# A change to a kernel

A Trainium2 kernel in Tile for eight cores. Each change is traced through the code before it is run; then its result is given, and at the end why.

## The inputs

From the reference program:

~~~python
kernel_name = 'mk_sandwich_d1_jaxref_r8_cc53a6'
~~~

The reference program's inputs, by name, type and shape, before any split over the cores:

~~~text
L0_attn_x: bfloat16 [1, 1024, 256]
L0_attn_w_norm: bfloat16 [256]
L0_attn_W_in: bfloat16 [1552, 256]
L0_attn_w_conv: bfloat16 [512, 1, 4]
L0_attn_dt_bias: bfloat16 [16]
L0_attn_A_log: bfloat16 [16]
L0_attn_W_h2i: bfloat16 [512, 16]
L0_attn_W_out: bfloat16 [256, 512]
L0_ffn_gate_w: bfloat16 [64, 256]
L0_ffn_e_bias: bfloat16 [64]
L0_ffn_w1: bfloat16 [64, 128, 256]
L0_ffn_w2: bfloat16 [64, 256, 128]
L0_ffn_shared_up_w: bfloat16 [512, 256]
L0_ffn_shared_down_w: bfloat16 [256, 512]
~~~

## The kernel

This version passes the check below.

~~~python
import concourse.bass as bass
from concourse import mybir
AF = mybir.ActivationFunctionType
ALU = mybir.AluOpType
ET = mybir.EngineType
BF = mybir.dt.bfloat16
F32 = mybir.dt.float32
F32R = mybir.dt.float32r
F16 = mybir.dt.float16
G8 = [list(range(8))]
CORES = ("core_a", "core_b", "hbm")
E1 = 1e-5
E2 = 1.1920929e-07
def input_shard_spec():
    return {
        "L0_attn_x": (None, CORES, None),
        "L0_ffn_w1": (CORES, None, None),
        "L0_ffn_w2": (CORES, None, None),
    }
def kernel(tc, ins, outs):
    nc = tc.nc
    V, S, P, T = nc.vector, nc.scalar, nc.gpsimd, nc.tensor
    a = {k.replace("L0_attn_", "").replace("L0_ffn_", ""): v for k, v in ins.items()}
    out = outs[0]
    with tc.sbuf_pool(name="sb", bufs=1) as sb, tc.psum_pool(name="pp", bufs=1) as pp, tc.tile_pool(name="dr", bufs=1, space=bass.MemoryType.DRAM) as dr, \
            tc.manual_schedule(engines={ET.Activation, ET.DVE, ET.PE, ET.SP, ET.Pool}):
        def t(name, shape, dt=F32):
            return sb.tile(shape, dt, name=name, tag=name)
        def bank(tag, shape, dt=F32):
            bank.n += 1
            return pp.tile(shape, dt, name=f"p{bank.n}", tag=tag)
        bank.n = 0
        tpn = [0]
        def tpbank(shape=(128, 8, 128)):
            tpn[0] ^= 1
            return bank(f"tp{tpn[0]}", list(shape), BF)
        def evS(d, s):
            S.copy(d, s)
        def evV(d, s):
            V.tensor_copy(d, s)
        def gather(dst, src, shared=None, **kw):
            with tc.collective(replica_groups=G8, shared_outs=[(shared if shared is not None else dst)], sems=1) as cc:
                (recv,) = cc.sems
                inc = cc.remote_dma_broadcast_einops(dst, src, remote_sem=recv, **kw)
                cc.wait_inc(recv, inc, acquire=[(shared if shared is not None else dst)])
        AG = dict(repeat="R p f -> S p R f")
        A2A = dict(rearrange="R p S f -> S p R f")
        xt = t("xt", [128, 256], BF)
        nc.sync.dma_start(out=xt[:], in_=a["x"][0, :, :])
        wdt = t("wdt", [16, 256], BF)
        S.dma_start(out=wdt[:], in_=a["W_in"][1024:1040, :])
        wnb = t("wnb", [128, 2], BF)
        S.dma_start(out=wnb[:], in_=a["w_norm"][:].rearrange("(k p) -> p k", p=128))
        S.preload_act_table_set("natural_log_exp_and_others")
        dcol = t("dcol", [16, 2], BF)
        S.dma_start(out=dcol[:, 0:1], in_=a["dt_bias"][:].unsqueeze(1))
        wxi = t("wxi", [128, 4, 256], BF)
        nc.sync.dma_start(out=wxi[:], in_=a["W_in"][512:1024, :].rearrange("(k p) d -> p k d", p=128))
        wbc = t("wbc", [128, 4, 256], BF)
        nc.sync.dma_start(out=wbc[:], in_=a["W_in"][1040:1552, :].rearrange("(k p) d -> p k d", p=128))
        wz = t("wz", [128, 4, 256], BF)
        nc.sync.dma_start(out=wz[:], in_=a["W_in"][0:512, :].rearrange("(k p) d -> p k d", p=128))
        wh = t("wh", [128, 4, 16], BF)
        nc.sync.dma_start(out=wh[:], in_=a["W_h2i"].rearrange("(k p) h -> p k h", p=128))
        wo = t("wo", [128, 2, 512], BF)
        nc.sync.dma_start(out=wo[:], in_=a["W_out"].rearrange("(k p) i -> p k i", p=128))
        pid = V.partition_id()
        identb = t("identb", [128, 128], BF)
        P.memset(identb[:], 1.0)
        P.affine_select(identb[:], identb[:], pattern=[[-1, 128]], compare_op=ALU.is_equal, fill=0.0, base=0, channel_multiplier=1)
        identf = t("identf", [128, 128])
        P.memset(identf[:], 1.0)
        cb = t("cb", [128, 3])
        P.memset(cb[:, 0:1], E1)
        P.memset(cb[:, 1:2], E1 * E2)
        P.memset(cb[:, 2:3], 1.0)
        hr = t("hr", [128, 9, 6], F16)
        P.memset(hr[:], 0.0)
        P.affine_select(identf[:], identf[:], pattern=[[-1, 128]], compare_op=ALU.is_equal, fill=0.0, base=0, channel_multiplier=1)
        wcb = t("wcb", [128, 4, 4], BF)
        P.dma_start(out=wcb[:], in_=a["w_conv"].rearrange("(k p) o t -> p k (o t)", p=128))
        rep = t("rep", [16, 2, 8, 16], BF)
        P.memset(rep[:], 1.0)
        P.affine_select(rep[:], rep[:], pattern=[[-8, 2], [-1, 8], [0, 16]], compare_op=ALU.is_equal, fill=0.0, base=0, channel_multiplier=1)
        dg = t("dg", [128, 4, 4, 128], BF)
        def diag(m0, m1):
            v = dg[:, m0:m1].rearrange("p m j f -> p (m j) f")
            P.affine_select(v, wcb[:, m0:m1, :].rearrange("p m j -> p (m j)").unsqueeze(2).broadcast_to([128, 4 * (m1 - m0), 128]),
                            pattern=[[0, 4 * (m1 - m0)], [-1, 128]], compare_op=ALU.is_equal, fill=0.0, base=0, channel_multiplier=1)
        def stats(src, nm):
            st = t("st" + nm, [128, 6])
            mv = t("mv" + nm, [128, 2])
            V.bn_stats(st[:], src)
            V.bn_aggr(mv[:], st[:])
            return mv
        def rsq(mv, nm, scale=1.0, bias=None):
            l = t("ln" + nm, [128, 1])
            r = t("rs" + nm, [128, 1])
            S.activation(l[:], mv[:, 1:2], AF.Ln, bias=cb[:, 0:1] if bias is None else bias, scale=scale)
            S.activation(r[:], l[:], AF.Exp, scale=-0.5)
            return r
        mv0 = stats(xt[:], "0")
        s0 = rsq(mv0, "0", scale=1.0 + E2, bias=cb[:, 1:2])
        r1 = rsq(mv0, "r1")
        S.dma_start(out=dcol[:, 1:2], in_=a["A_log"][:].unsqueeze(1))
        def transposes(chunks, ps=None):
            ps = tpbank() if ps is None else ps
            for i, c in enumerate(chunks):
                T.transpose(ps[:, i, :], c, identb[:])
            return ps
        def transpose_set(dst, chunks, evac):
            ps = transposes(chunks)
            evac(dst, ps[:])
        def warm(n, w=4):
            tpn[0] ^= 1
            ps = bank(f"tp{tpn[0]}", [128, w, 128])
            for i in range(n):
                T.matmul(ps[:], lhsT=identb[:], rhs=identb[:].unsqueeze(1).broadcast_to([128, w, 128]), start=True, stop=True)
        warm(4)
        psd = tpbank((128, 2, 16))
        for k in range(2):
            T.transpose(psd[:, k, :], wdt[:, k * 128:(k + 1) * 128], identb[0:16, 0:16])
        wdtT = t("wdtT", [128, 2, 16, 16], BF)
        V.tensor_copy(wdtT[:], psd[:].unsqueeze(3).broadcast_to([128, 2, 16, 16]))
        warm(2)
        xs = t("xs", [128, 256])
        V.tensor_scalar(xs[:], xt[:], mv0[:, 0:1], s0[:], op0=ALU.subtract, op1=ALU.mult)
        wn = t("wn", [128, 2])
        V.tensor_copy(wn[:], wnb[:])
        wxiT = t("wxiT", [128, 2, 4, 128], BF)
        pwx = tpbank()
        for c in range(4):
            T.transpose(pwx[:, c, :], wxi[:, c, 0:128], identb[:])
        pxT = [bank("b5", [128, 128]), bank("b1", [128, 128])]
        xnT = t("xnT", [128, 2, 131], F16)
        xnL = t("xnL", [128, 2, 128], F16)
        for k in range(2):
            T.transpose(pxT[k][:], xs[:, k * 128:(k + 1) * 128], identf[:])
        for c in range(4):
            T.transpose(pwx[:, 4 + c, :], wxi[:, c, 128:256], identb[:])
        S.activation(xnT[:, 0, 3:131], pxT[0][:], AF.Copy, scale=wn[:, 0:1])
        V.tensor_scalar(xnT[:, 1, 3:131], pxT[1][:], wn[:, 1:2], None, op0=ALU.mult)
        hs = t("hs", [128, 2, 3], F16)
        V.tensor_copy(hs[:], xnT[:, :, 128:131])
        gather(hr[:, 1:9, :], hs[:].rearrange("p a b -> p (a b)"), shared=hr[:], **AG)
        su = t("su", [128, 4, 256], BF)
        w1 = t("w1", [128, 8, 256], BF)
        w2 = t("w2", [128, 8, 2, 128], BF)
        sd = t("sd", [128, 2, 512], BF)
        for w in (w1, su, sd):
            P.memset(w[0:1, 0, 0:2], 0.0)
        P.memset(w2[0:1, 0, 0, 0:2], 0.0)
        V.tensor_copy(wxiT[:].rearrange("p k c f -> p (k c) f"), pwx[:])
        for k in (1, 0):
            V.scalar_tensor_tensor(xnL[:, k, :], pxT[k][:], wn[:, k:k + 1], xnT[:, k, 3:131], op0=ALU.mult, op1=ALU.subtract)
        diag(0, 2)
        diag(2, 4)
        hp = t("hp", [128, 2, 9])
        P.memset(hp[:], 0.0)
        zer = t("zer", [128, 128])
        P.memset(zer[:], 0.0)
        gw = t("gw", [64, 256], BF)
        nc.sync.dma_start(out=gw[:], in_=a["gate_w"][:, :])
        eb = t("eb", [128, 64], BF)
        nc.sync.dma_start(out=eb[:], in_=a["e_bias"][:].unsqueeze(0).broadcast_to([128, 64]))
        nc.sync.dma_start(out=w1[:], in_=a["w1"].rearrange("e i d -> i e d"))
        nc.sync.dma_start(out=su[:], in_=a["shared_up_w"].rearrange("(k p) d -> p k d", p=128))
        nc.sync.dma_start(out=sd[:], in_=a["shared_down_w"].rearrange("(k p) i -> p k i", p=128))
        nc.sync.dma_start(out=w2[:], in_=a["w2"].rearrange("e (p k) i -> p e k i", k=2))
        pdt = bank("b0", [128, 2, 128])
        for m in range(2):
            T.matmul(pdt[:, m, :], lhsT=rep[:, m].rearrange("p h n -> p (h n)"), rhs=dcol[:, 0:1].broadcast_to([16, 128]), start=True, stop=False)
            for k in range(2):
                T.matmul(pdt[:, m, :], lhsT=wdtT[:, k, m * 8:(m + 1) * 8, :].rearrange("p h n -> p (h n)"), rhs=xnT[:, k, 3:131], start=False, stop=(k == 1))
        pxi = [bank("b3", [128, 2, 131]), bank("b4", [128, 2, 131])]
        for m in range(4):
            for k in range(2):
                T.matmul(pxi[m // 2][:, m % 2, 3:131], lhsT=wxiT[:, k, m, :], rhs=xnT[:, k, 3:131], start=(k == 0), stop=(k == 1))
        ab = t("ab", [128, 2, 128])
        ee = t("ee", [128, 2, 128])
        ll = t("ll", [128, 2, 128])
        sp = t("sp", [128, 2, 128])
        eA = t("eA", [128, 2])
        nA = t("nA", [128, 2])
        for k in range(2):
            S.activation(ab[:, k, :], pdt[:, k, :], AF.Abs)
        for k in range(2):
            S.activation(ee[:, k, :], ab[:, k, :], AF.Exp, scale=-1.0)
        for k in range(2):
            S.activation(ll[:, k, :], ee[:, k, :], AF.Ln, bias=cb[:, 2:3])
        warm(3, 2)
        pA = bank("b2", [128, 2])
        for k in range(2):
            T.matmul(pA[:, k:k + 1], lhsT=rep[:, k].rearrange("p h n -> p (h n)"), rhs=dcol[:, 1:2], start=True, stop=True)
        V.tensor_copy(xnT[:, :, 0:3], hr[:, bass.ds(pid, 1), :].rearrange("p o (a b) -> p (o a) b", b=3))
        for m in range(4):
            for k in range(2):
                T.matmul(pxi[m // 2][:, m % 2, 0:3], lhsT=wxiT[:, k, m, :], rhs=xnT[:, k, 0:3], start=(k == 0), stop=(k == 1))
        xib = t("xib", [128, 4, 131], F16)
        S.activation(eA[:], pA[:], AF.Exp)
        V.scalar_tensor_tensor(sp[:, 0, :], pdt[:, 0, :], 0.0, ll[:, 0, :], op0=ALU.max, op1=ALU.add)
        V.tensor_scalar(nA[:], eA[:], -1.0, None, op0=ALU.mult)
        V.scalar_tensor_tensor(sp[:, 1, :], pdt[:, 1, :], 0.0, ll[:, 1, :], op0=ALU.max, op1=ALU.add)
        V.tensor_copy(xib[:, 0:2, :], pxi[0][:])
        V.tensor_copy(xib[:, 2:4, :], pxi[1][:])
        wbcT = t("wbcT", [128, 2, 4, 128], BF)
        transpose_set(wbcT[:].rearrange("p k c f -> p (k c) f"),
                      [wbc[:, c, k * 128:(k + 1) * 128] for k in range(2) for c in range(4)], evV)
        HP = t("HP", [128, 4, 128])
        dA = t("dA", [128, 2, 128])
        for k in range(2):
            S.activation(dA[:, k, :], sp[:, k, :], AF.Exp, scale=nA[:, k:k + 1])
        S.preload_act_table_set("silu_and_others")
        def proj(dst, wT):
            i = 0
            for l in range(2):
                for k in range(2):
                    T.matmul(dst, lhsT=wT(k), rhs=(xnL[:, k, :] if l else xnT[:, k, 3:131]), start=(i == 0), stop=(i == 3))
                    i += 1
        mm = t("mm", [128, 2, 128], BF)
        P.memset(mm[:], 1.0 / 32)
        for j in range(2):
            v = mm[:, j, :].rearrange("p (h n) -> p h n", n=16)
            P.affine_select(v, v, pattern=[[-32, 8], [0, 16]], compare_op=ALU.is_ge, fill=0.0, base=128 * j, channel_multiplier=1)
            P.affine_select(v, v, pattern=[[32, 8], [0, 16]], compare_op=ALU.is_ge, fill=0.0, base=31 - 128 * j, channel_multiplier=-1)
        whx = t("whx", [128, 4, 16, 16], BF)
        P.tensor_copy(whx[:], wh[:].unsqueeze(3).broadcast_to([128, 4, 16, 16]))
        warm(2, 2)
        pcv = [bank("b5", [128, 2, 128]), bank("b1", [128, 2, 128])]
        for m in range(4):
            for j in range(4):
                T.matmul(pcv[m // 2][:, m % 2, :], lhsT=dg[:, m, j, :], rhs=xib[:, m, j:j + 128], start=(j == 0), stop=(j == 3))
        sx = t("sx", [128, 4, 128], F16)
        for k in range(2):
            S.activation(sx[:, 2 * k:2 * k + 2, :], pcv[k][:], AF.Silu)
        pB = bank("b2", [128, 2, 128])
        for m in range(2):
            proj(pB[:, m, :], lambda k: wbcT[:, k, m, :])
        tB = t("tB", [128, 2, 128])
        for k in range(2):
            V.tensor_tensor_scan(HP[:, k, :], dA[:, k, :], zer[:], 1.0, op0=ALU.mult, op1=ALU.add)
        V.tensor_tensor(tB[:], sp[:], pB[:], op=ALU.mult)
        wzT = t("wzT", [128, 2, 4, 128], BF)
        pwz = transposes([wz[:, c, k * 128:(k + 1) * 128] for k in range(2) for c in range(4)])
        S.copy(wzT[:].rearrange("p k c f -> p (k c) f"), pwz[:])
        pxm = [bank("b4", [128, 128]), bank("b0", [128, 128])]
        u = t("u", [128, 2, 128])
        for k in range(2):
            for j in range(2):
                T.matmul(pxm[k][:], lhsT=mm[:, j, :], rhs=sx[:, 2 * k + j, :], start=(j == 0), stop=(j == 1))
            V.tensor_tensor(u[:, k, :], tB[:, k, :], pxm[k][:], op=ALU.mult)
        for k in range(2):
            V.tensor_tensor_scan(HP[:, 2 + k, :], dA[:, k, :], u[:, k, :], 0.0, op0=ALU.mult, op1=ALU.add)
        pl = t("pl", [128, 4])
        V.tensor_copy(pl[:], HP[:, :, 127])
        R = t("R", [128, 8, 4])
        gather(R[:], pl[:], **AG)
        ones = t("ones", [128, 128], BF)
        P.memset(ones[:], 1.0)
        tri = t("tri", [128, 128], BF)
        P.affine_select(tri[:], ones[:], pattern=[[1, 128]], compare_op=ALU.is_gt, fill=0.0, base=0, channel_multiplier=-1)
        iot = t("iot", [128, 4, 64, 2], BF)
        P.iota(iot[:], pattern=[[0, 4], [1, 64], [0, 2]], base=-64, channel_multiplier=0, allow_small_or_imprecise_dtypes=True)
        hz = t("hz", [128, 4, 258], BF)
        P.memset(hz[:], 0.0)
        whT = t("whT", [128, 2, 4, 128], F32R)
        transpose_set(whT[:].rearrange("p k c f -> p (k c) f"),
                      [whx[:, c, 8 * k:8 * k + 8, :].rearrange("p h n -> p (h n)") for k in range(2) for c in range(4)], evS)
        pC = bank("b5", [128, 2, 128])
        for m in range(2):
            proj(pC[:, m, :], lambda k: wbcT[:, k, 2 + m, :])
        gst = t("gst", [64, 6])
        V.bn_stats(gst[:], gw[:])
        gmv = t("gmv", [64, 2])
        V.bn_aggr(gmv[:], gst[:])
        xl = t("xl", [128, 256])
        V.tensor_scalar(xl[:], xt[:], mv0[:, 0:1], r1[:], op0=ALU.subtract, op1=ALU.mult)
        hc0 = t("hc0", [128, 2, 128])
        V.tensor_tensor(hc0[:], HP[:, 2:4, :], pC[:], op=ALU.mult)
        CC = t("CC", [128, 2, 128])
        V.tensor_tensor(CC[:], HP[:, 0:2, :], pC[:], op=ALU.mult)
        woT = t("woT", [128, 4, 2, 128], F32R)
        transpose_set(woT[:].rearrange("p c k f -> p (c k) f"),
                      [wo[:, k, c * 128:(c + 1) * 128] for c in range(4) for k in range(2)], evS)
        pz = bank("b3", [128, 4, 128])
        for m in range(4):
            proj(pz[:, m, :], lambda k: wzT[:, k, m, :])
        sz = t("sz", [128, 4, 128])
        S.activation(sz[:], pz[:], AF.Silu)
        S.preload_act_table_set("natural_log_exp_and_others")
        gcf = t("gcf", [64, 256])
        P.tensor_scalar(gcf[:], gw[:], gmv[:, 0:1], -1.0, op0=ALU.subtract, op1=ALU.mult)
        po = bank("b4", [128, 256])
        T.matmul(po[:], lhsT=identf[:], rhs=xl[:], start=True, stop=False)
        for k in range(2):
            V.tensor_tensor_scan(hp[:, k, 1:9], R[:, :, k], R[:, :, 2 + k], 0.0, op0=ALU.mult, op1=ALU.add)
        hin = t("hin", [128, 2])
        V.tensor_copy(hin[:], hp[:, :, bass.ds(pid, 1)].rearrange("p k o -> p (k o)"))
        hc = t("hc", [128, 2, 128], F32R)
        for k in range(2):
            V.scalar_tensor_tensor(hc[:, k, :], CC[:, k, :], hin[:, k:k + 1], hc0[:, k, :], op0=ALU.mult, op1=ALU.add)
        ebm = t("ebm", [128, 1])
        V.tensor_reduce(ebm[:], eb[:], axis=mybir.AxisListType.X, op=ALU.min)
        ebp = t("ebp", [128, 64])
        V.tensor_scalar(ebp[:], eb[:], ebm[:], 2.0 ** -10, op0=ALU.subtract, op1=ALU.add)
        pyi = [bank("b1", [128, 2, 128]), bank("b0", [128, 2, 128])]
        yg = t("yg", [128, 4, 128], F32R)
        for m in range(4):
            for k in range(2):
                T.matmul(pyi[m // 2][:, m % 2, :], lhsT=whT[:, k, m, :], rhs=hc[:, k, :], start=(k == 0), stop=(k == 1))
        w1T = t("w1T", [128, 2, 8, 128], BF)
        transpose_set(w1T[:, 0, :, :], [w1[:, e, 0:128] for e in range(8)], evS)
        for i in range(2):
            V.tensor_tensor(yg[:, 2 * i:2 * i + 2, :], pyi[i][:], sz[:, 2 * i:2 * i + 2, :], op=ALU.mult)
        for m in range(4):
            T.matmul(po[:], lhsT=yg[:, m, :], rhs=woT[:, m, :, :].rearrange("p k f -> p (k f)"), start=False, stop=(m == 3))
        pm2 = t("pm2", [128, 2])
        V.tensor_reduce(pm2[:], identf[:].rearrange("p (s e) -> p e s", e=2), axis=mybir.AxisListType.X, op=ALU.add)
        mv1 = stats(po[:], "1")
        q1 = rsq(mv1, "1")
        transpose_set(w1T[:, 1, :, :], [w1[:, e, 128:256] for e in range(8)], evS)
        x2p = t("x2p", [128, 256])
        V.scalar_tensor_tensor(x2p[:], po[:], q1[:], xt[:], op0=ALU.mult, op1=ALU.add)
        psg = bank("b2", [128, 2, 64])
        for k in range(2):
            T.transpose(psg[:, k, :], gcf[:, k * 128:(k + 1) * 128], identf[0:64, 0:64])
        gT = t("gT", [128, 2, 64], F32R)
        S.copy(gT[:], psg[:])
        warm(1)
        px2 = bank("b1", [128, 2, 128])
        for k in range(2):
            T.transpose(px2[:, k, :], x2p[:, k * 128:(k + 1) * 128], identf[:])
        mv2 = stats(x2p[:], "2")
        x2T = t("x2T", [128, 2, 128], F32R)
        V.tensor_copy(x2T[:], px2[:])
        q2 = rsq(mv2, "2")
        plg = bank("b3", [128, 64])
        for k in range(2):
            T.matmul(plg[:], lhsT=x2T[:, k, :], rhs=gT[:, k, :], start=(k == 0), stop=(k == 1))
        xn2b = t("xn2b", [128, 256], BF)
        V.tensor_scalar(xn2b[:], x2p[:], mv2[:, 0:1], q2[:], op0=ALU.subtract, op1=ALU.mult)
        xr = t("xr", [128, 8, 256], BF)
        gather(xr[:], xn2b[:], **AG)
        warm(2)
        en = t("en", [128, 64])
        S.activation(en[:], plg[:], AF.Exp, scale=q2[:])
        sco = t("sco", [128, 64])
        S.activation(sco[:], en[:], AF.Ln, bias=cb[:, 2:3])
        S.activation(sco[:], sco[:], AF.Exp, scale=-1.0)
        sc = t("sc", [128, 8, 8])
        V.tensor_tensor(sc[:].rearrange("p g e -> p (g e)"), sco[:], ebp[:], op=ALU.add)
        g8 = t("g8", [128, 8, 8])
        for g in range(8):
            V.max(g8[:, g, :], sc[:, g, :])
        gs = t("gs", [128, 8])
        V.tensor_tensor(gs[:], g8[:, :, 0], g8[:, :, 1], op=ALU.add)
        gtop = t("gtop", [128, 8])
        V.max(gtop[:], gs[:])
        mk = t("mk", [128, 8, 8])
        V.scalar_tensor_tensor(mk[:], gs[:].unsqueeze(2).broadcast_to([128, 8, 8]), gtop[:, 3:4], sc[:], op0=ALU.is_ge, op1=ALU.mult)
        etop = t("etop", [128, 8])
        mkf = mk[:].rearrange("p g e -> p (g e)")
        V.max(etop[:], mkf)
        Mv = t("Mv", [128, 8, 8], BF)
        V.tensor_scalar(Mv[:], mk[:], etop[:, 5:6], None, op0=ALU.is_ge)
        M = t("M", [128, 8, 8], BF)
        gather(M[:], Mv[:], **A2A)
        wsel = t("wsel", [128, 64])
        wsum = t("wsum", [128, 1])
        V.scalar_tensor_tensor(wsel[:], mkf, etop[:, 5:6], sco[:], op0=ALU.is_ge, op1=ALU.mult, accum_out=wsum[:])
        wden = t("wden", [128, 1])
        V.tensor_scalar(wden[:], wsum[:], 1e-20, 0.4, op0=ALU.add, op1=ALU.mult)
        wr = t("wr", [128, 1])
        V.reciprocal(wr[:], wden[:])
        gv = t("gv", [128, 8, 8], BF)
        V.tensor_scalar(gv[:].rearrange("p g e -> p (g e)"), wsel[:], wr[:], None, op0=ALU.mult)
        gr = t("gr", [128, 8, 8], BF)
        gather(gr[:], gv[:], **A2A)
        suT = t("suT", [128, 2, 4, 128], BF)
        transpose_set(suT[:].rearrange("p k c f -> p (k c) f"),
                      [su[:, c, k * 128:(k + 1) * 128] for k in range(2) for c in range(4)], evS)
        sdT = t("sdT", [128, 4, 2, 128], BF)
        transpose_set(sdT[:].rearrange("p c k f -> p (c k) f"),
                      [sd[:, k, c * 128:(c + 1) * 128] for c in range(4) for k in range(2)], evS)
        psl = bank("b5", [128, 2], BF)
        T.transpose(psl[:, 0:1], iot[0:1, 0, :, :].rearrange("p s e -> p (s e)"), identb[0:1, 0:1])
        scol = t("scol", [128, 1])
        S.copy(scol[:], psl[:, 0:1])
        psx = bank("b1", [128, 2, 128], BF)
        for k in range(2):
            T.transpose(psx[:, k, :], xn2b[:, k * 128:(k + 1) * 128], identb[:])
        xhT = t("xhT", [128, 2, 128], BF)
        S.copy(xhT[:], psx[:])
        w2T = t("w2T", [128, 8, 256], BF)
        for hf in range(2):
            transpose_set(w2T[:, 4 * hf:4 * hf + 4, :].rearrange("p e (f k) -> p e k f", k=2),
                          [w2[:, e, k, :] for e in range(4 * hf, 4 * hf + 4) for k in range(2)],
                          lambda d, p_: S.copy(d, p_.rearrange("p (e k) f -> p e k f", k=2)))
        phs = bank("b2", [128, 4, 128])
        for m in range(4):
            for k in range(2):
                T.matmul(phs[:, m, :], lhsT=suT[:, k, m, :], rhs=xhT[:, k, :], start=(k == 0), stop=(k == 1))
        ppos = bank("b1", [128, 8, 8])
        T.matmul(ppos[:], lhsT=tri[:], rhs=M[:], start=True, stop=False)
        for i in range(7):
            T.matmul(ppos[:, i + 1:8, :], lhsT=ones[:], rhs=M[:, i:i + 1, :].broadcast_to([128, 7 - i, 8]), start=False, stop=(i == 6))
        pmv = t("pmv", [128, 8, 8], BF)
        V.scalar_tensor_tensor(pmv[:], M[:], -64.0, ppos[:], op0=ALU.mult, op1=ALU.add)
        pT = tpbank((64, 128))
        T.transpose(pT[:], pmv[:].rearrange("p j e -> p (j e)"), identb[:])
        pmT = t("pmT", [64, 128], BF)
        S.copy(pmT[:], pT[:])
        pmD = dr.tile([8, 8, 128], BF, name="pmD", tag="pmD")
        nc.sync.dma_start(out=pmD[:].rearrange("e j t -> j e t"), in_=pmT[:])
        B = t("B", [128, 4, 1024], BF)
        OHT = t("OHT", [128, 4, 1024], BF)
        def bload(eng, e, t0, t1):
            eng.dma_start(out=B[e:128:2, :, t0:t1],
                          in_=pmD[:].rearrange("(c e) j t -> e c (j t)", e=2)[e, :, t0:t1].unsqueeze(0).broadcast_to([64, 4, t1 - t0]))
        bload(nc.sync, 0, 0, 256)
        bload(nc.sync, 0, 256, 512)
        bload(nc.sync, 0, 512, 1024)
        bload(nc.sync, 1, 512, 1024)
        hsr = t("hsr", [128, 4, 128], BF)
        S.activation(hsr[:], phs[:], AF.Relu)
        hsq = t("hsq", [128, 4, 128], BF)
        S.activation(hsq[:], hsr[:], AF.Square)
        OH = [[t(f"OH{h}{j}", [128, 2, 64, 2], BF) for j in range(8)] for h in range(2)]
        pxd = [[bank("b3", [128, 256]), bank("b4", [128, 256])], [bank("b5", [128, 256]), bank("b0", [128, 256])]]
        xd = [t(f"xd{h}", [128, 2, 2, 64, 2], BF) for h in range(2)]
        def oh(h, j):
            V.tensor_tensor(OH[h][j][:], iot[:, 2 * h:2 * h + 2], pmv[:, j, 4 * h:4 * h + 4].rearrange("p (c e) -> p c e", e=2).unsqueeze(2).broadcast_to([128, 2, 64, 2]), op=ALU.is_equal)
        def gat(h, j):
            for k in range(2):
                T.matmul(pxd[h][k][:], lhsT=xr[:, j, k * 128:(k + 1) * 128], rhs=OH[h][j][:].rearrange("p c s e -> p (c s e)"), start=(j == 0), stop=(j == 7))
        def xdv(h, k):
            return xd[h][:, k].rearrange("p c s e -> p (c s e)")
        def iseq(q):
            V.tensor_scalar(OHT[:, :, 256 * q:256 * q + 256], B[:, :, 256 * q:256 * q + 256], scol[:], None, op0=ALU.is_equal)
        pup0 = bank("b2", [128, 4, 64])
        pup = [pup0[:, 0:2], pup0[:, 2:4], bank("b3", [128, 2, 64])[:], bank("tp0", [128, 2, 64])[:]]
        def up(h):
            for e in range(4):
                for k in range(2):
                    T.matmul(pup[2 * h + e // 2][:, e % 2, :], lhsT=w1T[:, k, 4 * h + e, :], rhs=xd[h][:, k, e // 2, :, e % 2], start=(k == 0), stop=(k == 1))
        hr1 = t("hr1", [128, 8, 64], BF)
        hr1v = hr1[:].rearrange("p (c e) s -> p c e s", e=2)
        hzv = hz[:].rearrange("p c (e x) -> p c e x", e=2)[:, :, :, 0:128].rearrange("p c e (s t) -> p c e s t", t=2)[:, :, :, :, 0]
        pg = bank("b1", [128, 4, 2])
        def pgs(c):
            h, cc_ = c // 2, c % 2
            for j in range(8):
                T.matmul(pg[:, c, :], lhsT=OH[h][j][:].rearrange("p c s e -> p c (s e)")[:, cc_, :], rhs=gr[:, j, 2 * c:2 * c + 2], start=(j == 0), stop=(j == 7))
        pyd = [bank(b, [128, 256]) for b in ("b4", "b2", "b5", "b0")]
        def down(c):
            for e in range(2):
                T.matmul(pyd[c][:], lhsT=hz[:, c, 128 * e:128 * e + 128], rhs=w2T[:, 2 * c + e, :], start=(e == 0), stop=(e == 1))
        yd = t("yd", [128, 4, 256], BF)
        gsm = t("gsm", [128, 4, 2])
        gsl = t("gsl", [128, 4])
        for j in range(8):
            oh(0, j)
            gat(0, j)
        for k in range(2):
            S.copy(xdv(0, k), pxd[0][k][:])
        bload(P, 1, 0, 256)
        bload(P, 1, 256, 512)
        for j in range(8):
            oh(1, j)
            gat(1, j)
            if j == 3:
                up(0)
        S.activation(hr1[:, 0:4, :], pup0[:], AF.Relu)
        V.tensor_tensor(hzv[:, 0:2], hr1v[:, 0:2], hr1v[:, 0:2], op=ALU.mult)
        S.copy(xdv(1, 0), pxd[1][0][:])
        V.tensor_copy(xdv(1, 1), pxd[1][1][:])
        iseq(0)
        for c in range(3):
            pgs(c)
        up(1)
        pgs(3)
        for c in (2, 3):
            S.activation(hr1[:, 2 * c:2 * c + 2, :], pup[c], AF.Relu)
        V.tensor_tensor(gsm[:], pg[:], pm2[:].unsqueeze(1).broadcast_to([128, 4, 2]), op=ALU.mult)
        V.tensor_tensor(gsl[:], gsm[:, :, 0], gsm[:, :, 1], op=ALU.add)
        for c in (2, 3):
            V.tensor_tensor(hzv[:, c], hr1v[:, c], hr1v[:, c], op=ALU.mult)
        DS = (0, 128, 208, 256)
        NP = 3
        dw = [DS[h + 1] - DS[h] for h in range(NP)]
        part = [t(f"part{h}", [128, 8, dw[h]], BF) for h in range(NP)]
        rr = [t(f"rr{h}", [128, 8, dw[h]], BF) for h in range(NP)]
        def sct(dst, h, j, c):
            T.matmul(dst, lhsT=OHT[:, c, 128 * j:128 * j + 128], rhs=yd[:, c, DS[h]:DS[h + 1]], start=(c == 0), stop=(c == 3))
        for c in range(4):
            down(c)
        for c in (0, 1, 3):
            S.activation(yd[:, c, :], pyd[c][:], AF.Copy, scale=gsl[:, c:c + 1])
        iseq(1)
        V.tensor_scalar(yd[:, 2, :], pyd[2][:], gsl[:, 2:3], None, op0=ALU.mult)
        pe = [bank(b, [128, dw[0]]) for b in ("b1", "b3", "tp1", "tp0")]
        for c0 in (0, 2):
            for j in range(4):
                for c in (c0, c0 + 1):
                    sct(pe[j][:], 0, j, c)
        iseq(2)
        iseq(3)
        for j in range(4):
            (evV if j % 2 else evS)(part[0][:, j, :], pe[j][:])
        tags = iter(("b4", "b2", "b5", "b0", "b1", "b3", "tp0", "tp1", "b4"))
        for h, groups in enumerate((((4, 6), (6, 7), (7, 8)), ((0, 4), (4, 7), (7, 8)), ((0, 4), (4, 7), (7, 8)))):
            for g, (j0, j1) in enumerate(groups):
                po2 = bank(next(tags), [128, j1 - j0, dw[h]])
                for j in range(j0, j1):
                    for c in range(4):
                        sct(po2[:, j - j0, :], h, j, c)
                (evV if g % 2 else evS)(part[h][:, j0:j1, :], po2[:])
        with tc.collective(replica_groups=G8, shared_outs=[r[:] for r in rr], sems=NP) as cc:
            rs = cc.sems
            incs = [cc.remote_dma_broadcast_einops(rr[h][:], part[h][:], remote_sem=rs[h], **A2A) for h in range(NP)]
            for h in range(NP):
                cc.wait_inc(rs[h], incs[h], acquire=[rr[h][:]])
        mr = t("mr", [128, 1])
        V.tensor_tensor(mr[:], mv1[:, 0:1], q1[:], op=ALU.mult)
        x2 = t("x2", [128, 256])
        V.tensor_scalar(x2[:], x2p[:], mr[:], None, op0=ALU.subtract)
        st3 = t("st3", [128, NP, 6])
        pacc = [bank(b, [128, w]) for b, w in zip(("b2", "b5", "b0"), dw)]
        sdf = sdT[:].rearrange("p c k f -> p c (k f)")
        for h in range(NP):
            for m in range(4):
                T.matmul(pacc[h][:], lhsT=hsq[:, m, :], rhs=sdf[:, m, DS[h]:DS[h + 1]], start=(m == 0), stop=False)
        for h in range(NP):
            for j in range(8):
                T.matmul(pacc[h][:], lhsT=identb[:], rhs=rr[h][:, j, :], start=False, stop=(j == 7))
            V.bn_stats(st3[:, h, :], pacc[h][:])
        mv3 = t("mv3", [128, 2])
        V.bn_aggr(mv3[:], st3[:].rearrange("p h s -> p (h s)"))
        q3 = rsq(mv3, "3")
        fl = t("fl", [128, 256])
        fo = t("fo", [128, 256], BF)
        for h in range(NP):
            V.tensor_scalar(fl[:, DS[h]:DS[h + 1]], pacc[h][:], mv3[:, 0:1], None, op0=ALU.subtract)
        V.scalar_tensor_tensor(fo[:], fl[:], q3[:], x2[:], op0=ALU.mult, op1=ALU.add)
        fin = t("fin", [128, 8, 256], BF)
        FS = (0, 32, 72, 108, 128)
        fv = [fin[FS[i]:FS[i + 1]] for i in range(4)]
        with tc.collective(replica_groups=G8, shared_outs=fv, sems=4) as cc:
            fs = cc.sems
            inc = [cc.remote_dma_broadcast_einops(fv[i], fo[FS[i]:FS[i + 1], :], remote_sem=fs[i], **AG) for i in range(4)]
            for i in range(4):
                cc.wait_inc(fs[i], inc[i], acquire=[fv[i]])
        ov = out[0].rearrange("(r p) f -> p r f", p=128)
        for i in range(4):
            (S if i % 2 else nc.sync).dma_start(out=ov[FS[i]:FS[i + 1]], in_=fv[i])
~~~

## The check

Each version is built for the chip and then run in the instruction-level simulator with its race detector on. The run must end, and the outputs must be finite and agree with the reference within bounds. A version can fail by a data race, a semaphore race, a deadlock, NaN or inf, wrong values, a read of memory that it has not written, or a refusal by the build. The simulator fills memory that was never written with NaN and refuses most reads of bytes that still belong to an earlier tile. Tile gives a tile its slot at its first write; tiles of one tag take their slots in the order in which the code first writes them, while other ready work may be reordered; a deadlock over slots is found when the kernel is built.

## Change 1, to the kernel above

~~~diff
--- before.py
+++ after.py
@@ -446,11 +446,11 @@
         hr1 = t("hr1", [128, 8, 64], BF)
         hr1v = hr1[:].rearrange("p (c e) s -> p c e s", e=2)
         hzv = hz[:].rearrange("p c (e x) -> p c e x", e=2)[:, :, :, 0:128].rearrange("p c e (s t) -> p c e s t", t=2)[:, :, :, :, 0]
-        pg = bank("b1", [128, 4, 2])
+        pg = [bank("b1", [128, 2, 2]), bank("tp1", [128, 2, 2])]
         def pgs(c):
             h, cc_ = c // 2, c % 2
             for j in range(8):
-                T.matmul(pg[:, c, :], lhsT=OH[h][j][:].rearrange("p c s e -> p c (s e)")[:, cc_, :], rhs=gr[:, j, 2 * c:2 * c + 2], start=(j == 0), stop=(j == 7))
+                T.matmul(pg[h][:, cc_, :], lhsT=OH[h][j][:].rearrange("p c s e -> p c (s e)")[:, cc_, :], rhs=gr[:, j, 2 * c:2 * c + 2], start=(j == 0), stop=(j == 7))
         pyd = [bank(b, [128, 256]) for b in ("b4", "b2", "b5", "b0")]
         def down(c):
             for e in range(2):
@@ -458,6 +458,9 @@
         yd = t("yd", [128, 4, 256], BF)
         gsm = t("gsm", [128, 4, 2])
         gsl = t("gsl", [128, 4])
+        def gsum(h):
+            V.tensor_tensor(gsm[:, 2 * h:2 * h + 2], pg[h][:], pm2[:].unsqueeze(1).broadcast_to([128, 2, 2]), op=ALU.mult)
+            V.tensor_tensor(gsl[:, 2 * h:2 * h + 2], gsm[:, 2 * h:2 * h + 2, 0], gsm[:, 2 * h:2 * h + 2, 1], op=ALU.add)
         for j in range(8):
             oh(0, j)
             gat(0, j)
@@ -472,19 +475,19 @@
                 up(0)
         S.activation(hr1[:, 0:4, :], pup0[:], AF.Relu)
         V.tensor_tensor(hzv[:, 0:2], hr1v[:, 0:2], hr1v[:, 0:2], op=ALU.mult)
+        for c in range(3):
+            pgs(c)
         S.copy(xdv(1, 0), pxd[1][0][:])
         V.tensor_copy(xdv(1, 1), pxd[1][1][:])
+        gsum(0)
         iseq(0)
-        for c in range(3):
-            pgs(c)
         up(1)
         pgs(3)
         for c in (2, 3):
             S.activation(hr1[:, 2 * c:2 * c + 2, :], pup[c], AF.Relu)
-        V.tensor_tensor(gsm[:], pg[:], pm2[:].unsqueeze(1).broadcast_to([128, 4, 2]), op=ALU.mult)
-        V.tensor_tensor(gsl[:], gsm[:, :, 0], gsm[:, :, 1], op=ALU.add)
         for c in (2, 3):
             V.tensor_tensor(hzv[:, c], hr1v[:, c], hr1v[:, c], op=ALU.mult)
+        gsum(1)
         DS = (0, 128, 208, 256)
         NP = 3
         dw = [DS[h + 1] - DS[h] for h in range(NP)]
@@ -498,7 +501,7 @@
             S.activation(yd[:, c, :], pyd[c][:], AF.Copy, scale=gsl[:, c:c + 1])
         iseq(1)
         V.tensor_scalar(yd[:, 2, :], pyd[2][:], gsl[:, 2:3], None, op0=ALU.mult)
-        pe = [bank(b, [128, dw[0]]) for b in ("b1", "b3", "tp1", "tp0")]
+        pe = [bank(b, [128, dw[0]]) for b in ("b1", "b3", "tp0", "tp1")]
         for c0 in (0, 2):
             for j in range(4):
                 for c in (c0, c0 + 1):
@@ -541,9 +544,10 @@
         fo = t("fo", [128, 256], BF)
         for h in range(NP):
             V.tensor_scalar(fl[:, DS[h]:DS[h + 1]], pacc[h][:], mv3[:, 0:1], None, op0=ALU.subtract)
-        V.scalar_tensor_tensor(fo[:], fl[:], q3[:], x2[:], op0=ALU.mult, op1=ALU.add)
+        for d0, d1 in ((0, DS[2]), (DS[2], 256)):
+            V.scalar_tensor_tensor(fo[:, d0:d1], fl[:, d0:d1], q3[:], x2[:, d0:d1], op0=ALU.mult, op1=ALU.add)
         fin = t("fin", [128, 8, 256], BF)
-        FS = (0, 32, 72, 108, 128)
+        FS = (0, 40, 64, 104, 128)
         fv = [fin[FS[i]:FS[i + 1]] for i in range(4)]
         with tc.collective(replica_groups=G8, shared_outs=fv, sems=4) as cc:
             fs = cc.sems
~~~

### Trace

1. The diff, hunk by hunk.
   - `pg` becomes two F32 tiles `[128, 2, 2]`, one of tag `b1` and one of tag `tp1`. `pgs(c)` writes `pg[h][:, cc_, :]`.
   - New `gsum(h)` holds two VectorE operations on columns `2h:2h+2` of `gsm` and `gsl`.
   - `pgs(0..2)` moves in front of the `xdv(1, ·)` evacuations, `gsum(0)` goes before `iseq(0)`, and `gsum(1)` goes after the last `hzv` products. The two old whole-tile operations are removed.
   - The `pe` tags change from `b1, b3, tp1, tp0` to `b1, b3, tp0, tp1`.
   - The `fo` operation splits at column 208. `FS` becomes `(0, 40, 64, 104, 128)`.

2. Which tile holds `tp1` before `pg[1]`? Every `warm` and `tpbank` call flips `tpn`. Counting from 0: warm(4) 1, `psd` 0, warm(2) 1, `pwx` 0, warm(3,2) 1, `wbcT` 0, warm(2,2) 1, `pwz` 0, `whT` 1, `woT` 0, first `w1T` 1, second `w1T` 0, warm(1) 1, warm(2) 0, `suT` 1, `sdT` 0, `w2T` half 0 is 1, half 1 is 0, `pT` 1. So `pT` is the predecessor on `tp1`, and `pup[3]` follows `w2T` half 1 on `tp0`. The only reader of `pT` is `S.copy(pmT[:], pT[:])`, which sits on ScalarE long before the `hr1` activations and needs nothing from the later matmuls. The slot is free when `pgs(2)` writes it.

3. Tag order. On `tp1` the code gives `pT`, `pg[1]`, `pe[3]`, then the eighth `po2`. On `tp0` it gives `w2T` half 1, `pup[3]`, `pe[2]`, then the seventh `po2`. First writes on the TensorE queue follow the same order: `pgs(2)` precedes the `sct` calls, and `up(1)` precedes `pe[2]`. On `b1` the order is `ppos`, `pg[0]`, `pe[0]`, fifth `po2`. `ppos` is read by the `pmv` operation before any `oh`, so `pgs(0)` is not held either.

4. Can the moved `pgs` read something not yet written? `pgs(0)` and `pgs(1)` use `OH[0][j]`, all written in the first loop. `pgs(2)` has h = 1, cc_ = 0 and reads `OH[1][j]`. The second loop issues `oh(1, j)` for j = 0 to 7 before the moved lines, so each has its writer ahead. `gr` comes from the gather whose `wait_inc` precedes all of this; its send of `gv` depends on no later matmul. `xd[1]` is not read by `pgs`, so moving ahead of its evacuation loses no producer.

5. Do accumulation groups in one bank damage each other? `pgs(2)` runs j = 0 with start and j = 7 with stop into `pg[1][:, 0, :]`. Then `up(1)` writes `b3` and `tp0`, and `pgs(3)` starts a group in `pg[1][:, 1, :]`. Its start clears the bits of the whole bank, but the Trainium skill's PSUM page says only bits are cleared, not data. The group for c = 2 has already ended, so its sums stay. In `pg[0]`, c = 0 ends before c = 1 starts.

6. Is there a bank conflict on the earlier read? `gsum(0)` reads `pg[0]` in `b1` while TensorE may be running `up(1)` (`b3`, `tp0`) or `pgs(2)` and `pgs(3)` (`tp1`). The tags are b0 to b5, tp0 and tp1, eight bufs=1 slots padded to a bank each, so these are different banks. `gsum(1)` reads `tp1` after `pgs(3)`, its tracked producer. The next writer of `b1` is `pe[0]` and of `tp1` is `pe[3]`; each waits for the release by the `gsum` reader.

7. Could the releases form a cycle? VectorE order is the `xdv(1, 1)` copy, `gsum(0)`, `iseq(0)`, `hzv` for c = 2 and 3, `gsum(1)`, `iseq(1)`, the `yd` row 2, `iseq(2)`, `iseq(3)`. `gsum(0)` needs `pgs(1)`. The `hzv` products need ScalarE activations, which need `up(1)`. `gsum(1)` needs `pgs(3)`. On TensorE all of these come before `down` and `sct`. TensorE at `pe[3]`, c = 0, needs `gsum(1)`, `iseq(1)` and `yd` column 0, the last needing `down(0)` already issued. Every edge points back to an earlier instruction, and the chain ends.

8. `pe` after the swap. For c0 = 0, j runs 0 to 3 over `b1`, `b3`, `tp0`, `tp1`; for c0 = 2 the same four groups finish. The open groups are in four different banks, so starts do not meet. `pe[1]` waits for `pup[2]`, and `pe[2]` for `pup[3]`, both read by the relu loop on ScalarE. Evacuation goes S, V, S, V; the later `po2` on `tp0` waits for the S copy of `pe[2]` and that on `tp1` for the V copy of `pe[3]`. Both copies precede those groups in the code.

9. Shapes and values of `gsum`. `pg[h][:]` is [128, 2, 2], `pm2[:].unsqueeze(1)` broadcasts to [128, 2, 2], and the output slice `gsm[:, 2h:2h+2]` matches. The sum has operands of shape [128, 2]. Only one input lies in PSUM. `pm2` is reduced from `identf` well before. For c = 3: h = 1, cc_ = 1, stored in `gsm[:, 3]`, and `gsl[:, 3:4]` is read by the ScalarE scale, after `gsum(1)`. Both halves cover columns 0 to 3, so nothing unwritten is read.

10. The split `fo`. The ranges 0:208 and 208:256 cover all 256 columns, and `fl` is written over 0:128, 128:208 and 208:256. `fo` rows are sent only after both pieces, since each send reads every column.

11. `FS`. Slices have 40, 24, 40 and 24 rows, sum 128, no overlap. Starts 40 and 104 are not at a quadrant edge, but only DMAs use these slices; the former cuts 72 and 108 were no better aligned. Are sender, `fv[i]` and `ov` consistent? All three take `FS[i]:FS[i+1]`, each has its own semaphore `fs[i]`, and the wait uses the returned `inc[i]`, so no constant is left stale. The helper's own limits on row counts are not printed; 40 rows already occurs, and 24 is a multiple of 8.

12. Forecast: no fault was found. The riskiest new access is the write of `pg[1]` into `tp1` and its release to `pe[3]`; it is closed by `S.copy(pmT[:], pT[:])` ahead of it and by `gsum(1)` standing before `iseq(1)` on VectorE. What remains open is only the unseen broadcast helper with 24 rows. The version should pass.

Verdict before the run: it passes the check (chance of passing: 91 in 100).

### Result

The version passed the check.

## Why change 1 passed

A near version read memory that it had not written, or went out of bounds:

~~~text
concourse.bass_interp.WorkerFailure: Worker process crashed during simulation: 1 (exit code 1), 2 (exit code 1), 3 (exit code 1), 4 (exit code 1), 5 (exit code 1), 6 (exit code 1), 7 (exit code 1), 8 (exit code 1)
Worker 1 raised RuntimeError: Attempt to read data for psum tensor p50_691 (id: 50) accessed memory that's potentially conflicting with
- p41_638 (line 31, id: 41)
(The other workers' errors are in this exception's `raised`, and on stderr.)
~~~

From that version to this one:

~~~diff
--- before.py
+++ after.py
@@ -476,10 +476,10 @@
         S.activation(hr1[:, 0:4, :], pup0[:], AF.Relu)
         V.tensor_tensor(hzv[:, 0:2], hr1v[:, 0:2], hr1v[:, 0:2], op=ALU.mult)
+        for c in range(3):
+            pgs(c)
         S.copy(xdv(1, 0), pxd[1][0][:])
         V.tensor_copy(xdv(1, 1), pxd[1][1][:])
         gsum(0)
         iseq(0)
-        for c in range(3):
-            pgs(c)
         up(1)
         pgs(3)
~~~

The place that broke in the near version was `gsum(0)`, whose first operation reads all of `pg[0]`. In this version the loop `for c in range(3): pgs(c)` stands before it, so `pgs(0)` and `pgs(1)` have written both halves of `pg[0]`, and Tile has a write on which to hang the read.

In the near version the same loop stood after `gsum(0)` and `iseq(0)`. Counting `bank` calls, p41 is `ppos` and p50 is `pg[0]`, both of tag `b1`. A tile gets its slot only at its first write, so at the read `pg[0]` held nothing of its own and the bytes were still those of `ppos`; the message names exactly that pair. The deciding rule comes from the stated check: most reads of bytes that still belong to an earlier tile are refused.

In the kernel before the change, the whole-tile product into `gsm` came after `pgs(3)`, so the split created the new order requirement. `gsum(1)` meets it too, since `pgs(3)` stands above it. On `tp1`, the earlier tile `pT` is read by `S.copy(pmT[:], pT[:])` before `pgs(2)` is written in the code, and `pe[3]` comes after `gsum(1)`. No run on a chip is shown.

The trace in hindsight. The forecast was right. Step 7 decided it: it places `gsum(0)` after the matmuls it needs ("`gsum(0)` needs `pgs(1)`") and finds every edge pointing backwards. Step 4 supports it by showing that the moved `pgs` have their own inputs written.

The recounts hold: `pT` on `tp1`, the fifth, seventh and eighth `po2` on `b1`, `tp0` and `tp1`, and rows 40 + 24 + 40 + 24 = 128.

The closing step picked the `tp1` slot as the riskiest access; the near run points instead to the first read of `pg[0]` in `b1`, which no step quoted as a line order. Step 11 left the broadcast helper's handling of 24 rows open; the pass settles that for the simulator only.

To carry over. When a reduction over one PSUM tile is split and its halves move earlier, check that each half's read stands after every write of the tile it reads in code order, since before its first write the tile has no slot and the bank may still belong to the tag's previous tile.
